# Decoder stack: attention layers, quantised feed-forward layers, low-rank adapters, layer normalisation

A Trainium2 kernel in raw Bass, and a series of changes to it. Each change is traced through the code, then its result is given.

Five engine streams run one decoder over 8 token tiles of 128 rows, and semaphores alone order them. SP loads weight codes into a two-slot buffer `codes`; the scalar engine and GPSIMD each turn a tile of codes into four rows of `line`, the vector engine joins the rows into `w`, and GPSIMD scales the result. The tensor engine multiplies into eight PSUM banks, which the vector and scalar engines read back. A last feed-forward part, with semaphores named `t_...`, casts its codes straight into `w` and counts each finished half tile of gate-times-up products on `t_h`. Several semaphores are primed by the vector engine at the start, so that the first passes over a two-slot buffer need no special case.

## The inputs

The reference program's inputs, by name, type and shape:

~~~text
x: float32 [8, 128, 512]
ctx_4096: float32 [8, 128, 512]
L0_attn_Wqk_w: float32 [128, 512]
L0_attn_Wqk_b: float32 [128]
L0_attn_Wv_w: float32 [64, 512]
L0_attn_Wv_b: float32 [64]
L0_attn_Wo_w: float32 [512, 64]
L0_attn_Wo_b: float32 [512]
L0_ffn_W: float32 [512, 512]
L0_ffn_b: float32 [512]
L0_ffn_A: float32 [64, 512]
L0_ffn_B: float32 [512, 64]
L0_ffn_gate_w: float32 [4, 512]
L0_ffn_gate_b: float32 [4]
L1_attn_codes_attn: int32 [4, 512, 512]
L1_attn_scales_attn: float32 [4, 512, 8]
L1_attn_codes_gu: int32 [2, 1792, 512]
L1_attn_scales_gu: float32 [2, 1792, 8]
L1_attn_codes_down: int32 [512, 1792]
L1_attn_scales_down: float32 [512, 28]
L1_attn_lora_A_h: float32 [6, 16, 512]
L1_attn_lora_A_down: float32 [16, 1792]
L1_attn_lora_B_attn: float32 [4, 512, 16]
L1_attn_lora_B_gu: float32 [2, 1792, 16]
L1_attn_lora_B_down: float32 [512, 16]
L1_xattn_Wq: float32 [512, 512]
L1_xattn_bq: float32 [512]
L1_xattn_Wk: float32 [512, 512]
L1_xattn_bk: float32 [512]
L1_ffn_gate_t: int32 [1792, 512]
L1_ffn_up_t: int32 [1792, 512]
L1_ffn_down_t: int32 [512, 1792]
L1_ffn_gate_s: float32 [1792]
L1_ffn_up_s: float32 [1792]
L1_ffn_down_s: float32 [512]
~~~

## The kernel

This version passes the check below. Parts that the changes do not touch are left out, as marked.

~~~python
from contextlib import ExitStack
import numpy as np
import concourse.bass as bass
from concourse import mybir
F32 = mybir.dt.float32
I32 = mybir.dt.int32
ALU = mybir.AluOpType
ACT = mybir.ActivationFunctionType
AX = mybir.AxisListType
P = 128
NT = 8
T = NT * P
D = 512
KD = D // P
FF = 1792
NF = FF // P
HEADS, HD = 8, 8
NQ = 4
QR = P // NQ
RANKS = (8, 16, 32, 64)
RMAX = RANKS[-1]
NR = len(RANKS)
R1 = 16
BLOCK = 64
NB = D // BLOCK
CH = 1024
TG = T // 512
LN_EPS = 1e-5
# ... lines 29 to 33 left out
    def near(v, n):
        out, up, down = [v], v, v
        for _ in range(n):
            up, down = np.nextafter(up, np.float32(np.inf)), np.nextafter(down, np.float32(-np.inf))
            out += [up, down]
        return out
# ... lines 40 to 57 left out
LINES = _lines()
NEG, POS = (0, 1, 2, 3), (4, 5, 6, 7)
DQ = 7
C_QKV, C_O, C_GU, C_DN = 0, 6, 8, 8 + NF
C_END = C_DN + NF
def decoder_kernel(nc, i, out):
    ctx = ExitStack()
    with ctx:
        def sb(name, shape, dt=F32):
            return ctx.enter_context(nc.sbuf_tensor(name, shape, dt))
        def sem(name):
            return ctx.enter_context(nc.semaphore(name))
# ... lines 70 to 105 left out
        def early(n):
            at[0] += n
            return arena[:, at[0] - n:at[0]]
# ... lines 109 to 130 left out
        def heads(n):
            at[0] += n
            return fold_flat[:, at[0] - n:at[0]]
# ... lines 134 to 146 left out
        bank = [ctx.enter_context(nc.psum_tensor(f"bank{n}", [P, 512], F32)) for n in range(2)]
        heads_ps = ctx.enter_context(nc.psum_tensor("bank2345", [P, 4, 512], F32))
        bank += [heads_ps[:, n, :] for n in range(4)]
        bank += [ctx.enter_context(nc.psum_tensor(f"bank{n}", [P, 512], F32)) for n in (6, 7)]
        gu_fold = heads_ps[:, 2:4, :].rearrange("p b c -> p (b c)")
        in_x = [sem(f"in_x{n}") for n in range(4)]
        in_qk, in_v, in_bias, in_xn, in_wo0 = sem("in_qk"), sem("in_v"), sem("in_bias"), sem("in_xn"), sem("in_wo0")
        in_ffn0, in_lora = sem("in_ffn0"), sem("in_lora")
        in_ctx = [sem(f"in_ctx{n}") for n in range(2)]
# ... lines 156 to 171 left out
        xt_ps, xt_ready = sem("xt_ps"), sem("xt_ready")
        qkv_ps, qk_ready, v_ready = sem("qkv_ps"), sem("qk_ready"), sem("v_ready")
        s_ps, max_ready, max_ps, aug_ready, sT_ps, p_ready = (sem(n) for n in ("s_ps", "max_ready", "max_ps", "aug_ready", "sT_ps", "p_ready"))
        pv_ps, att_ready, attT_ps, attT_ready, o_ps = (sem(n) for n in ("pv_ps", "att_ready", "attT_ps", "attT_ready", "o_ps"))
# ... lines 176 to 181 left out
        x_ps, x_max, x_exp, xpT_ps, xpT_ready, xo_ps = (sem(n) for n in ("x_ps", "x_max", "x_exp", "xpT_ps", "xpT_ready", "xo_ps"))
        t_cast, t_gate_ps, t_up_ps, t_sil, t_h, t_gu_used = (sem(n) for n in ("t_cast", "t_gate_ps", "t_up_ps", "t_sil", "t_h", "t_gu_used"))
        t_dcast, t_hu, t_used, t_d_ps = (sem(n) for n in ("t_dcast", "t_hu", "t_used", "t_d_ps"))
        out_done = sem("out_done")
        pool_seen, sp_seen = sem("pool_seen"), sem("sp_seen")
        block = ctx.enter_context(nc.Block())
        def codes_landed(eng, c, i):
            if isinstance(c, int) and c < C_O:
                eng.wait_ge(in_codes[c % 2], 16 * (c // 2 + 1))
            elif isinstance(c, int) and c < C_GU:
                eng.wait_ge(in_codes[c % 2], 16 * (C_O // 2) + 48)
        @block.sync
        def _(sp):
            sp.dma_start(wqkT, i["wqkT"]).then_inc(in_qk, 16)
            for n in range(4):
                sp.dma_start(xT[:, :, 2 * n * P:2 * (n + 1) * P], i["xT"][:, :, 2 * n * P:2 * (n + 1) * P]).then_inc(in_x[n], 16)
                if n == 0:
                    sp.dma_start(wvT, i["wvT"]).then_inc(in_v, 16)
                    sp.dma_start(qk_b[:, :], i["qk_b"]).then_inc(in_bias, 16)
                    sp.dma_start(v_b[:, :], i["v_b"].partition_broadcast(P)).then_inc(in_bias, 16)
                    sp.dma_start(g_b[:, :], i["g_b"].partition_broadcast(P)).then_inc(in_bias, 16)
                    sp.dma_start(s_qkv[:, :], i["s_qkv"]).then_inc(in_bias, 16)
                    sp.dma_start(q_b[:, :], i["q_b"]).then_inc(in_bias, 16)
                    sp.dma_start(k_b[:, :], i["k_b"]).then_inc(in_bias, 16)
                    for c in range(2):
                        sp.dma_start(codes[:, c, :], i["c_qkv"][c]).then_inc(in_codes[c], 16)
            sp.dma_start(x[:, :, :], i["x"]).then_inc(in_xn, 16)
            sp.dma_start(wo0[0:65, :], i["wo0"]).then_inc(in_wo0, 16)
            for n in range(2):
                sp.dma_start(ctx_r[:, n, :], i["ctx"][:, n, :]).then_inc(in_ctx[n], 16)
                sp.dma_start(ctxT_r[:, n, :, :], i["ctxT"][:, :, n * P:(n + 1) * P]).then_inc(in_ctx[n], 16)
            sp.dma_start(w0T, i["w0T"]).then_inc(in_ffn0, 16)
            sp.dma_start(agT, i["agT"]).then_inc(in_ffn0, 16)
            sp.dma_start(bT0[0:RMAX + 1, :], i["bT0"]).then_inc(in_ffn0, 16)
            for dst, name in ((aT_3[0:3 * R1, :], "a_3"), (bT_3[0:3 * R1, :], "bT_3"), (aT_o[0:R1, :], "a_o"), (bT_o[0:R1, :], "bT_o"),
                              (a_g[:, :], "a_g"), (a_u[:, :], "a_u"), (bT_d[:, :], "bT_d"), (a_d, "a_d")):
                sp.dma_start(dst, i[name]).then_inc(in_lora, 16)
            sp.dma_start(ds[:, :], i["ds"].partition_broadcast(P)).then_inc(in_ds, 16)
            def slot_free(c):
                sp.wait_ge(neg_ready, 4 * (c - 1))
                sp.wait_ge(pos_ready, 4 * (c - 1))
                sp.wait_ge(scaled, c - 1)
                if not isinstance(c, int):
                    sp.sem_inc(sp_seen, 1)
            for c in range(2, C_GU):
                slot_free(c)
                if c < C_O:
                    sp.dma_start(codes[:, c % 2, :], i["c_qkv"][c]).then_inc(in_codes[c % 2], 16)
                else:
                    sp.dma_start(codes[:, c % 2, :], i["c_o"][c - C_O]).then_inc(in_codes[c % 2], 16)
                    for half in range(2):
                        sp.dma_start(scales[half * BLOCK:(half + 1) * BLOCK, c % 2, :],
                                     i["s_o"][c - C_O, half:half + 1, :].partition_broadcast(BLOCK)).then_inc(in_codes[c % 2], 16)
            for b in range(2, NT):
                sp.wait_ge(cx_ps, b - 1)
                sp.dma_start(ctx_r[:, b % 2, :], i["ctx"][:, b, :]).then_inc(in_ctx[b % 2], 16)
                sp.dma_start(ctxT_r[:, b % 2, :, :], i["ctxT"][:, :, b * P:(b + 1) * P]).then_inc(in_ctx[b % 2], 16)
            with sp.Fori(0, NF // 2) as n:
                for s in range(2):
                    j = 2 * n + s
                    slot_free(C_GU + j)
                    sp.wait_ge(folded, j + 1)
                    sp.sem_inc(sp_seen, 1)
                    sp.dma_start(codes[:, s, :], i["c_gu"][bass.ds(j, 1), :, :].rearrange("o p c -> (o p) c")).then_inc(in_gu[s], 16)
                    for half in range(2):
                        sp.dma_start(scales[half * BLOCK:(half + 1) * BLOCK, s, :],
                                     i["s_gu"][bass.ds(j, 1), half, :].partition_broadcast(BLOCK).rearrange("p o c -> p (o c)")).then_inc(in_gu[s], 16)
                    sp.dma_start(b_gu[:, s, :, :], i["bT_gu"][bass.ds(j, 1), :, :, :].rearrange("o r g c -> (o r) g c")).then_inc(in_gu[s], 16)
            with sp.Fori(0, NF // 2) as n:
                for s in range(2):
                    j = 2 * n + s
                    slot_free(C_DN + j)
                    sp.dma_start(codes[:, s, 0:D], i["c_dn"][bass.ds(j, 1), :, :].rearrange("o p c -> (o p) c")).then_inc(in_dn[s], 16)
                    for half in range(2):
                        sp.dma_start(scales[half * BLOCK:(half + 1) * BLOCK, s, 0:D],
                                     i["s_dn"][bass.ds(j, 1), half, :].partition_broadcast(BLOCK).rearrange("p o c -> p (o c)")).then_inc(in_dn[s], 16)
            sp.wait_ge(d_ps, 1)
            sp.wait_ge(hu_ready, NF)
            sp.dma_start(ctxT1, i["ctxT"]).then_inc(in_ctx1, 16)
            sp.dma_start(wkT1, i["wkT1"]).then_inc(in_w1, 16)
            sp.dma_start(wqT1, i["wqT1"]).then_inc(in_w1, 16)
            sp.dma_start(ctx1, i["ctx"]).then_inc(in_ctx1, 16)
            sp.wait_ge(neg_ready, 4 * C_END)
            sp.wait_ge(pos_ready, 4 * C_END)
            with sp.Fori(0, NF // 2) as n:
                for s in range(2):
                    j = 2 * n + s
                    sp.wait_ge(t_h, 2 * j + 2)
                    sp.sem_inc(sp_seen, 1)
                    sp.wait_ge(t_cast, j + 1)
                    sp.sem_inc(sp_seen, 1)
                    sp.dma_start(codes[:, s, :], i["t_gu"][bass.ds(j, 1), :, :].rearrange("o p c -> (o p) c")).then_inc(in_tgu[s], 16)
                    sp.dma_start(ff_s[:, s, :], i["ts_gu"][bass.ds(j, 1), :, :].rearrange("o p c -> (o p) c")).then_inc(in_tgu[s], 16)
            sp.wait_ge(t_cast, NF + 2)
            with sp.Fori(0, NF // 2) as n:
                for s in range(2):
                    j = 2 * n + s
                    sp.wait_ge(t_dcast, j + 1)
                    sp.sem_inc(sp_seen, 1)
                    sp.dma_start(codes[:, s, 0:D], i["t_dn"][bass.ds(j, 1), :, :].rearrange("o p c -> (o p) c")).then_inc(in_tdn[s], 16)
            for b in range(NT):
                sp.wait_ge(ln_done, 5 * NT + b + 1)
                sp.dma_start(out[b, :, :], x[:, b, :]).then_inc(out_done, 16)
            sp.wait_ge(out_done, 16 * NT)
        @block.tensor
        def _(pe):
            def transpose_tile(b, src, dst):
                for k in range(KD):
                    last = pe.transpose(dst[:, k * P:(k + 1) * P], src[:, k * P:(k + 1) * P], ident[:, :])
                last.then_inc(xt_ps, 1)
            def qkv(b):
                if b == 0:
                    pe.wait_ge(in_qk, 16)
                    pe.wait_ge(in_v, 16)
                if b % 2 == 0:
                    pe.wait_ge(in_x[b // 2], 16)
                if b >= 1:
                    pe.wait_ge(qk_ready, b)
                    pe.wait_ge(v_ready, b)
                if b >= 2:
                    pe.wait_ge(att_ready, b - 1)
                t = slice(b * P, (b + 1) * P)
                for c in range(4):
                    for k in range(KD):
                        pe.matmul(bank[0][:, c * P:(c + 1) * P], wqkT[:, k, c * P:(c + 1) * P], xT[:, k, t],
                                  start=(k == 0), stop=(k == KD - 1))
                for k in range(KD):
                    last = pe.matmul(bank[1][:, 0:64], xT[:, k, t], wvT[:, k, :], start=(k == 0), stop=(k == KD - 1))
                last.then_inc(qkv_ps, 1)
            def scores(b):
                pe.wait_ge(qk_ready, b + 1)
                if b >= 1:
                    pe.wait_ge(p_ready, b)
                for a in range(2):
                    for j in range(NQ):
                        q = slice(QR * j, QR * (j + 1))
                        last = pe.matmul(bank[2 + j][:, a * P:(a + 1) * P], qk[q, b % 2, a, :], qk[q, b % 2, 2 + a, :],
                                         start=True, stop=True)
                last.then_inc(s_ps, 1)
            def max_rows(b):
                pe.wait_ge(max_ready, b + 1)
                if b >= 2:
                    pe.wait_ge(ln_sum, b - 1)
                for a in range(2):
                    last = pe.transpose(bank[7][:, a * P:(a + 1) * P], mz[:, a, :], ident[:, :])
                last.then_inc(max_ps, 1)
            def scores_T(b):
                pe.wait_ge(aug_ready, b + 1)
                for a in range(2):
                    for j in range(NQ):
                        q = slice(QR * j, QR * (j + 1))
                        last = pe.matmul(bank[2 + j][:, a * P:(a + 1) * P], qk[q, b % 2, 2 + a, :], q_aug[q, a, :],
                                         start=True, stop=True)
                last.then_inc(sT_ps, 1)
            def heads_out(b):
                pe.wait_ge(p_ready, b + 1)
                pe.wait_ge(v_ready, min(b + 2, NT))
                for h in range(HEADS):
                    last = pe.matmul(bank[1][:, h * (HD + 1):(h + 1) * (HD + 1)], pT[:, b % 2, h % NQ, h // NQ, :],
                                     v1[:, b % 2, h, :], start=True, stop=True)
                last.then_inc(pv_ps, 1)
            def heads_T(b):
                pe.wait_ge(att_ready, b + 1)
                if b >= 1:
                    pe.wait_ge(xt_ready, b)
                pe.transpose(bank[6][0:64, 0:P], att[:, b % 2, :], ident[:, :]).then_inc(attT_ps, 1)
            def o_proj(b):
                pe.wait_ge(attT_ready, b + 1)
                if b == 0:
                    pe.wait_ge(in_wo0, 16)
                pe.matmul(bank[7][:, :], attT[0:65, b % 2, :], wo0[0:65, :], start=True, stop=True).then_inc(o_ps, 1)
            def x_T(layer, b, n=6):
                pe.wait_ge(ln_done, layer * NT + b + 1)
                if n == 6 and layer:
                    pe.wait_ge(xt_ready, layer * NT + b)
                transpose_tile(b, x[:, b, :], bank[n])
# ... lines 358 to 377 left out
            def sims(b):
                pe.wait_ge(xt_ready, b + 1)
                pe.wait_ge(in_ctx[b % 2], 32 * (b // 2 + 1))
                if b >= 2:
                    pe.wait_ge(sim_exp, b - 1)
                for k in range(KD):
                    last = pe.matmul(bank[2 + b % 2][:, 0:P], xT[:, k, b * P:(b + 1) * P], ctxT_r[:, b % 2, k, :],
                                     start=(k == 0), stop=(k == KD - 1))
                last.then_inc(sim_ps, 1)
            def context(b):
                pe.wait_ge(sim_p, b + 1)
                if b >= 2:
                    pe.wait_ge(ln_sum, NT + b - 1)
                pe.matmul(bank[4 + b % 2][:, :], prob[:, b % 2, :], ctx_r[:, b % 2, :], start=True, stop=True).then_inc(cx_ps, 1)
# ... lines 392 to 412 left out
            def lora_T(b):
                pe.wait_ge(lm_ready, b + 1)
                if b >= 1:
                    pe.wait_ge(lmT_ready, b)
                pe.transpose(bank[7][0:RMAX, 0:P], lm[:, b % 2, :], ident[:, :]).then_inc(lm_ps, 1)
            def lora_out(b):
                pe.wait_ge(lmT_ready, b + 1)
                pe.matmul(bank[2 + b % 2][:, :], lmT[:, b % 2, :], bT0[0:RMAX + 1, :], start=False, stop=True).then_inc(f0_ps, 1)
# ... lines 421 to 458 left out
            def gu_lora(s, n):
                pe.wait_ge(in_gu[s], 64 * (n + 1))
                for k in range(KD):
                    for g, a in ((0, a_g), (1, a_u)):
                        c = (2 * k + g) * P
                        last = pe.matmul(gu_fold[:, c:c + P], a[:, k * P:(k + 1) * P], b_gu[:, s, g, :], start=True, stop=True)
                last.then_inc(folded, 1)
            def gu_tile(s, j):
                pe.wait_ge(w_ready, j + 1)
                for tg in range(TG):
                    pe.wait_ge(h_ready, 2 * j + tg + 1)
                    for g, done in ((0, gate_ps), (1, up_ps)):
                        for k in range(KD):
                            c = (2 * k + g) * P
                            last = pe.matmul(bank[2 * g + tg][:, :], w[:, s, c:c + P], xT[:, k, tg * 512:(tg + 1) * 512],
                                             start=(k == 0), stop=(k == KD - 1))
                        last.then_inc(done, 1)
# ... lines 476 to 489 left out
            def down_tile(s, j, w_sem, w_n, h_sem, h_n, used, first, last_one, done):
                pe.wait_ge(w_sem, w_n)
                pe.wait_ge(h_sem, h_n)
                for b in range(NT):
                    last = pe.matmul(bank[b][:, :], h_use[:, s, b * P:(b + 1) * P], w[:, s, 0:D], start=first, stop=last_one)
                last.then_inc(used, 1)
                if last_one:
                    return last
# ... lines 498 to 507 left out
            def project(wT, src, n):
                for c in range(KD):
                    for tg in range(TG):
                        m = n + c * TG + tg
                        if m >= 4:
                            pe.wait_ge(pj_ready, m - 3)
                        for k in range(KD):
                            last = pe.matmul(bank[m % 4][:, :], wT[:, k, c * P:(c + 1) * P], src[:, k, tg * 512:(tg + 1) * 512],
                                             start=(k == 0), stop=(k == KD - 1))
                        last.then_inc(pj_ps, 1)
# ... lines 518 to 521 left out
            project(wqT1, xT, KD * TG)
            pe.wait_ge(pj_ready, 2 * KD * TG)
            def x_scores(b):
                if b >= 2:
                    pe.wait_ge(x_exp, b - 1)
                for k in range(KD):
                    last = pe.matmul(bank[4 + b % 2][:, 0:P], qT1[:, k, b * P:(b + 1) * P], kT1[:, k, b * P:(b + 1) * P],
                                     start=(k == 0), stop=(k == KD - 1))
                last.then_inc(x_ps, 1)
            def x_probT(b):
                pe.wait_ge(x_exp, b + 1)
                if b >= 2:
                    pe.wait_ge(xpT_ready, b - 1)
                pe.transpose(bank[2 + b % 2][:, 0:P], prob[:, b % 2, :], ident[:, :]).then_inc(xpT_ps, 1)
            def x_out(b):
                pe.wait_ge(xpT_ready, b + 1)
                if b >= 2:
                    pe.wait_ge(ln_sum, 4 * NT + b - 1)
                pe.matmul(bank[b % 2][:, :], probT[:, b % 2, :], ctx1[:, b, :], start=True, stop=True).then_inc(xo_ps, 1)
            for t in range(NT + 2):
                if t < NT:
                    x_scores(t)
                if t >= 2:
                    x_T(4, t - 2)
                if 1 <= t <= NT:
                    x_probT(t - 1)
                    x_out(t - 1)
            def t_gu_tile(s, j):
                pe.wait_ge(t_cast, j + 3)
                for tg in range(TG):
                    pe.wait_ge(t_h, 2 * j + tg + 3)
                    for g, done in ((0, t_gate_ps), (1, t_up_ps)):
                        for k in range(KD):
                            c = (2 * k + g) * P
                            last = pe.matmul(bank[2 * g + tg][:, :], w[:, s, c:c + P], xT[:, k, tg * 512:(tg + 1) * 512],
                                             start=(k == 0), stop=(k == KD - 1))
                        last.then_inc(done, 1)
            pe.wait_ge(xt_ready, 6 * NT)
            with pe.Fori(0, NF // 2) as n:
                for s in range(2):
                    t_gu_tile(s, 2 * n + s)
            pe.wait_ge(t_h, 2 * NF + 4)
            down_tile(0, 0, t_dcast, 3, t_hu, 1, t_used, True, False, None)
            down_tile(1, 1, t_dcast, 4, t_hu, 2, t_used, False, False, None)
            with pe.Fori(1, NF // 2 - 1) as n:
                for s in range(2):
                    down_tile(s, None, t_dcast, 2 * n + s + 3, t_hu, 2 * n + s + 1, t_used, False, False, None)
            down_tile(0, NF - 2, t_dcast, NF + 1, t_hu, NF - 1, t_used, False, False, None)
            down_tile(1, NF - 1, t_dcast, NF + 2, t_hu, NF, t_d_ps, False, True, None)
        @block.scalar
        def _(act):
            def neg_lines(c, slot, n, e=CH):
                for line_n, freed in ((1, 1), (2, 3), (3, 5), (0, 7)):
                    if not (isinstance(c, int) and c == 0):
                        act.wait_ge(joined, DQ * (c - 1) + freed)
                    a, b = LINES[line_n]
                    nc.scalar.activation(line[:, line_n, 0:e], codes[:, slot, 0:e], ACT.Copy, bias=b, scale=a).then_inc(neg_ready, 1)
            def early_lines(c):
                codes_landed(act, c, None)
                neg_lines(c, c % 2, None)
            def gu_lines(s, n):
                act.wait_ge(in_gu[s], 64 * (n + 1))
                neg_lines(C_GU + 2 * n + s, s, n)
            def dn_lines(s, n):
                act.wait_ge(in_dn[s], 48 * (n + 1))
                neg_lines(C_DN + 2 * n + s, s, n, D)
            def x_T_out(m, n=6):
                act.wait_ge(xt_ps, m + 1)
                b = m % NT
                nc.scalar.activation(xT[:, :, b * P:(b + 1) * P], bank[n][:, :].rearrange("p (k t) -> p k t", k=KD),
                                     ACT.Copy).then_inc(xt_ready, 1)
            early_lines(0)
# ... lines 594 to 628 left out
                nc.scalar.activation(mT[:, c, :], bank[2 + c][:, :], ACT.Copy, scale=1.0 / 3.0).then_inc(m_ready, 1)
            gu_lines(0, 0)
            for b in range(NT):
                x_T_out(3 * NT + b)
            act.wait_ge(af_ps, 2 * KD)
            for j in range(NF):
                act.wait_ge(fold_ready, j + 1)
                nc.scalar.activation(fold[:, j, :], bank[4 + j % 2][:, :], ACT.Copy).then_inc(fold_kept, 1)
            def silu(j):
                for tg in range(TG):
                    act.wait_ge(gate_ps, 2 * j + tg + 1)
                    act.wait_ge(h_ready, 2 * j + tg + 1)
                    nc.scalar.activation(sil[:, tg, :], bank[tg][:, :], ACT.Silu).then_inc(sil_ready, 1)
            with act.Fori(0, NF // 2 - 1) as n:
                gu_lines(1, n)
                silu(2 * n)
                gu_lines(0, n + 1)
                silu(2 * n + 1)
            gu_lines(1, NF // 2 - 1)
            silu(NF - 2)
            dn_lines(0, 0)
            silu(NF - 1)
            def h_copy(s, j, n_free):
                if n_free is not None:
                    act.wait_ge(hu_used, n_free)
                nc.scalar.activation(h_use[:, s, :], hT[:, bass.ds(j, 1), :].rearrange("p o t -> p (o t)"), ACT.Copy).then_inc(hu_ready, 1)
            dn_lines(1, 0)
            act.wait_ge(h_ready, 2 * NF + 2)
            act.wait_ge(fold_ready, NF)
            h_copy(0, 0, None)
            h_copy(1, 1, None)
            with act.Fori(1, NF // 2) as n:
                for s in range(2):
                    dn_lines(s, n)
                    h_copy(s, 2 * n + s, 2 * n + s - 1)
            for b in range(NT):
                x_T_out(4 * NT + b, n=b)
            for m in range(2 * KD * TG):
                act.wait_ge(pj_ps, m + 1)
                if m == 0:
                    act.wait_ge(joined, DQ * C_END)
                c, tg = (m % (KD * TG)) // TG, m % TG
                dst, bias = (kT1, k_b) if m < KD * TG else (qT1, q_b)
                nc.scalar.activation(dst[:, c, tg * 512:(tg + 1) * 512], bank[m % 4][:, :], ACT.Identity,
                                     bias=bias[:, c:c + 1]).then_inc(pj_ready, 1)
            for t in range(NT + 2):
                if t < NT:
                    act.wait_ge(x_max, t + 1)
                    if t >= 2:
                        act.wait_ge(xpT_ps, t - 1)
                    nc.scalar.activation(prob[:, t % 2, :], bank[4 + t % 2][:, 0:P], ACT.Exp, bias=small[:, t % 2, 0:1],
                                         scale=float(D) ** -0.5, accum_out=small[:, t % 2, 1:2]).then_inc(x_exp, 1)
                if t >= 2:
                    x_T_out(5 * NT + t - 2)
                if 1 <= t <= NT:
                    act.wait_ge(xpT_ps, t)
                    if t >= 3:
                        act.wait_ge(xo_ps, t - 2)
                    nc.scalar.activation(probT[:, (t - 1) % 2, :], bank[2 + (t - 1) % 2][:, 0:P], ACT.Copy).then_inc(xpT_ready, 1)
            def t_gu_cast(s, n, free):
                act.wait_ge(in_tgu[s], 32 * (n + 1))
                if free is not None:
                    act.wait_ge(t_up_ps, free)
                nc.scalar.activation(w[:, s, :], codes[:, s, :], ACT.Copy).then_inc(t_cast, 1)
            def t_silu(s, j):
                for tg in range(TG):
                    act.wait_ge(t_gate_ps, 2 * j + tg + 1)
                    act.wait_ge(t_h, 2 * j + tg + 3)
                    nc.scalar.activation(sil[:, tg, :], bank[tg][:, :], ACT.Silu, scale=ff_s[:, s, 0:1]).then_inc(t_sil, 1)
            act.wait_ge(hu_used, NF - 1)
            act.wait_ge(d_ps, 1)
            t_gu_cast(0, 0, None)
            t_gu_cast(1, 0, None)
            with act.Fori(0, NF // 2 - 1) as n:
                t_silu(0, 2 * n)
                t_gu_cast(0, n + 1, 4 * n + 2)
                t_silu(1, 2 * n + 1)
                t_gu_cast(1, n + 1, 4 * n + 4)
            t_silu(0, NF - 2)
            t_silu(1, NF - 1)
            def t_dn(s, j, n, free):
                act.wait_ge(in_tdn[s], 16 * (n + 1))
                if free is not None:
                    act.wait_ge(t_used, free)
                nc.scalar.activation(w[:, s, 0:D], codes[:, s, 0:D], ACT.Copy).then_inc(t_dcast, 1)
                nc.scalar.activation(h_use[:, s, :], hT[:, bass.ds(j, 1), :].rearrange("p o t -> p (o t)"), ACT.Copy).then_inc(t_hu, 1)
            act.wait_ge(t_up_ps, 2 * NF)
            act.wait_ge(t_h, 2 * NF + 4)
            t_dn(0, 0, 0, None)
            t_dn(1, 1, 0, None)
            with act.Fori(1, NF // 2) as n:
                for s in range(2):
                    t_dn(s, 2 * n + s, n, 2 * n + s - 1)
        @block.gpsimd
        def _(pool):
            steps = [0]
            def link(ins):
                steps[0] += 1
                ins.then_inc(pool_step, 1)
                pool.wait_ge(pool_step, steps[0])
            link(nc.gpsimd.memset(ident[:, :], 0.0))
            nc.gpsimd.affine_select(out=ident[:, :], in_=ident[:, :], compare_op=ALU.not_equal, fill=1.0, base=0,
                                    pattern=[[-1, P]], channel_multiplier=1).then_inc(ident_ready, 1)
            link(nc.gpsimd.memset(minus_half[:, :], -0.5))
            def pos_lines(c, slot, e=CH):
                for line_n, freed in ((5, 2), (6, 4), (7, 6), (4, 7)):
                    if not (isinstance(c, int) and c == 0):
                        pool.wait_ge(joined, DQ * (c - 1) + freed)
                    if not isinstance(c, int):
                        pool.sem_inc(pool_seen, 1)
                    a, b = LINES[line_n]
                    nc.gpsimd.tensor_scalar(line[:, line_n, 0:e], codes[:, slot, 0:e], a, b, ALU.mult, ALU.add).then_inc(pos_ready, 1)
            def early_lines(c):
                codes_landed(pool, c, None)
                pos_lines(c, c % 2)
            def gu_lines(s, n):
                pool.wait_ge(in_gu[s], 64 * (n + 1))
                pos_lines(C_GU + 2 * n + s, s)
            def dn_lines(s, n):
                pool.wait_ge(in_dn[s], 48 * (n + 1))
                pos_lines(C_DN + 2 * n + s, s, D)
            def scale(c, s, e=CH):
                pool.wait_ge(joined, DQ * (c + 1))
                nc.gpsimd.tensor_tensor(w[:, s, 0:e], w[:, s, 0:e], scales[:, s, 0:e], ALU.mult).then_inc(scaled, 1)
# ... lines 753 to 768 left out
            def rstd_of(m):
                pool.wait_ge(ln_stats, m + 1)
                link(nc.gpsimd.tensor_scalar(rstd[:, m % 2, 0:1], mv[:, m % 2, 1:2], LN_EPS, None, ALU.add))
                nc.gpsimd.tensor_tensor(rstd[:, m % 2, 1:2], rstd[:, m % 2, 0:1], minus_half[:, :], ALU.pow).then_inc(ln_rstd, 1)
# ... lines 773 to 789 left out
            scale(C_DN - 2, 0)
            dn_lines(0, 0)
            scale(C_DN - 1, 1)
            with pool.Fori(0, NF // 2 - 1) as n:
                dn_lines(1, n)
                scale(C_DN + 2 * n, 0, D)
                dn_lines(0, n + 1)
                scale(C_DN + 2 * n + 1, 1, D)
            dn_lines(1, NF // 2 - 1)
            scale(C_END - 2, 0, D)
            scale(C_END - 1, 1, D)
# ... lines 801 to 803 left out
        def _(dve):
            steps = [0]
            def link(ins):
                steps[0] += 1
                ins.then_inc(dve_step, 1)
                dve.wait_ge(dve_step, steps[0])
            def join(c, s, e=CH):
                def L(n):
                    return line[:, n, 0:e]
# ... lines 813 to 824 left out
                dve.wait_ge(joined, base + 4)
                nc.vector.tensor_tensor(L(4), L(4), L(7), ALU.max).then_inc(joined, 1)
                dve.wait_ge(joined, base + 6)
                nc.vector.scalar_tensor_tensor(w[:, s, 0:e], L(4), 0.0, L(0), ALU.max, ALU.add).then_inc(joined, 1)
            def add_attention(c):
                if 2 <= c < C_O:
                    dve.wait_ge(scaled, c + 1)
                    half = c % 2
                    dst = wsum[:, 2 * half:2 * half + 2, :].rearrange("p j c -> p (j c)")
                    link(nc.vector.tensor_tensor(dst, dst, w[:, c % 2, :], ALU.add))
            def ln_head(m, add):
                b, s = m % NT, m % 2
                if m >= 2:
                    dve.wait_ge(ln_done, m - 1)
                add(rbuf[:, s, :], x[:, b, :])
                dve.wait_ge(ln_sum, m + 1)
                link(nc.vector.bn_stats(st[:, s, :], rbuf[:, s, :]))
                nc.vector.bn_aggr(mv[:, s, :], st[:, s, :]).then_inc(ln_stats, 1)
            def ln_tail(m):
                b, s = m % NT, m % 2
                dve.wait_ge(ln_rstd, m + 1)
                nc.vector.tensor_scalar(x[:, b, :], rbuf[:, s, :], mv[:, s, 0:1], rstd[:, s, 1:2],
                                        ALU.subtract, ALU.mult).then_inc(ln_done, 1)
            def plus(n):
                return lambda r, xb: nc.vector.tensor_tensor(r, xb, bank[n][:, :], ALU.add).then_inc(ln_sum, 1)
            nc.vector.memset(attT[64:65, :, :], 1.0)
            nc.vector.memset(lmT[64:65, :, :], 1.0)
            nc.vector.memset(mz[:, :, :], 0.0)
            nc.vector.memset(v1[:, :, :, HD:HD + 1], 1.0).then_inc(consts, 1)
            nc.vector.sem_inc(h_ready, 2)
            nc.vector.sem_inc(t_h, 4)
            nc.vector.sem_inc(t_cast, 2)
            nc.vector.sem_inc(t_dcast, 2)
            nc.vector.sem_inc(folded, 2)
            dve.wait_ge(consts, 1)
            def qkv_out(b):
                dve.wait_ge(qkv_ps, b + 1)
                if b >= 2:
                    dve.wait_ge(sT_ps, b - 1)
                    dve.wait_ge(pv_ps, b - 1)
                if b == 0:
                    dve.wait_ge(in_bias, 16 * 6)
                nc.vector.tensor_tensor(qk[:, b % 2, :, :], bank[0][:, :].rearrange("p (c t) -> p c t", c=4),
                                        qk_b[:, :].unsqueeze(2).to_broadcast([P, 4, P]), ALU.add).then_inc(qk_ready, 1)
                nc.vector.tensor_tensor(v1[:, b % 2, :, 0:HD], bank[1][:, 0:64].rearrange("p (h e) -> p h e", h=HEADS),
                                        v_b[:, :].rearrange("p (h e) -> p h e", h=HEADS), ALU.add).then_inc(v_ready, 1)
            def row_max(b):
                dve.wait_ge(s_ps, b + 1)
                s = b % 2
                link(nc.vector.tensor_reduce(small[:, s, 0:8].rearrange("p (j a) -> p j a", j=NQ),
                                             heads_ps[:, :, 0:2 * P].rearrange("p j (a k) -> p j a k", a=2), AX.X, ALU.max))
                if b >= 1:
                    dve.wait_ge(max_ps, b)
                nc.vector.tensor_scalar(mz[:, :, :].rearrange("p a (j r) -> p a j r", j=NQ)[:, :, :, HD],
                                        small[:, s, 0:8].rearrange("p (j a) -> p a j", j=NQ), -1.0, None, ALU.mult).then_inc(max_ready, 1)
            def augment(b):
                dve.wait_ge(max_ps, b + 1)
                if b >= 1:
                    dve.wait_ge(sT_ps, b)
                nc.vector.tensor_tensor(q_aug, qk[:, b % 2, 0:2, :], bank[7][:, 0:2 * P].rearrange("p (a t) -> p a t", a=2),
                                        ALU.add).then_inc(aug_ready, 1)
            def normalise_heads(b):
                dve.wait_ge(pv_ps, b + 1)
                s = b % 2
                o = bank[1][:, 0:HEADS * (HD + 1)].rearrange("p (h e) -> p h e", h=HEADS)
                link(nc.vector.reciprocal(small[:, s, 8:16], o[:, :, HD]))
                link(nc.vector.tensor_scalar(small[:, s, 16:24], small[:, s, 8:16], float(D // HEADS) ** -0.5, None, ALU.mult))
                if b >= 2:
                    dve.wait_ge(attT_ps, b - 1)
                nc.vector.tensor_tensor(att[:, s, :].rearrange("p (h e) -> p h e", h=HEADS), o[:, :, 0:HD],
                                        small[:, s, 16:24].unsqueeze(2).to_broadcast([P, HEADS, HD]), ALU.mult).then_inc(att_ready, 1)
# ... lines 896 to 973 left out
            def gu_add(c, s, j):
                dve.wait_ge(scaled, c + 1)
                dve.wait_ge(folded, j + 3)
                nc.vector.tensor_tensor(w[:, s, :], w[:, s, :], gu_fold, ALU.add).then_inc(w_ready, 1)
            def hidden(j):
                for tg in range(TG):
                    dve.wait_ge(sil_ready, 2 * j + tg + 1)
                    dve.wait_ge(up_ps, 2 * j + tg + 1)
                    nc.vector.tensor_tensor(hT[:, bass.ds(j, 1), tg * 512:(tg + 1) * 512].rearrange("p o t -> p (o t)"),
                                            sil[:, tg, :], bank[2 + tg][:, :], ALU.mult).then_inc(h_ready, 1)
            def slot_multiplied(j):
                dve.wait_ge(up_ps, 2 * j + 2)
# ... lines 986 to 1002 left out
            def dn_add(c, s, j):
                dve.wait_ge(scaled, c + 1)
                nc.vector.tensor_tensor(w[:, s, 0:D], w[:, s, 0:D], fold[:, bass.ds(j, 1), :].rearrange("p o c -> p (o c)"),
                                        ALU.add).then_inc(w_ready, 1)
# ... lines 1007 to 1036 left out
            with dve.Fori(0, NF // 2) as n:
                for s in range(2):
                    j = 2 * n + s
                    for tg in range(TG):
                        dve.wait_ge(t_sil, 2 * j + tg + 1)
                        dve.wait_ge(t_up_ps, 2 * j + tg + 1)
                        nc.vector.scalar_tensor_tensor(hT[:, bass.ds(j, 1), tg * 512:(tg + 1) * 512].rearrange("p o t -> p (o t)"),
                                                       bank[2 + tg][:, :], ff_s[:, s, 1:2], sil[:, tg, :],
                                                       ALU.mult, ALU.mult).then_inc(t_h, 1)
            dve.wait_ge(t_d_ps, 1)
            dve.wait_ge(in_ds, 16)
            for b in range(NT):
                m = 5 * NT + b
                def scaled_sum(r, xb):
                    link(nc.vector.tensor_tensor(r, bank[b][:, :], ds[:, :], ALU.mult))
                    nc.vector.tensor_tensor(r, r, xb, ALU.add).then_inc(ln_sum, 1)
# ... lines 1053 to 1061 left out
    def rows(m, n=P):
        return c(m.reshape(-1, n, m.shape[-1]).transpose(1, 0, 2))
# ... lines 1064 to 1071 left out
    def pairs(m):
        return c(m.reshape(2, 2, P, m.shape[-1]).transpose(0, 2, 1, 3).reshape(2, P, -1))
    def wide(g, u):
        m = np.stack([g, u]).reshape(2, NF, P, KD, P)
        return c(m.transpose(1, 4, 3, 0, 2).reshape(NF, P, KD * 2 * P))
# ... lines 1077 to 1100 left out
def kernel(**inputs):
    import concourse.bacc as bacc
    from concourse.bass_utils import run_bass_kernel_spmd
    nc = bacc.Bacc("TRN2", target_bir_lowering=False, num_devices=1)
    arrays, aps = {}, {}
    for name, a in layout(inputs).items():
        arrays[f"in_{name}"] = a
        aps[name] = nc.dram_tensor(f"in_{name}", a.shape, mybir.dt.from_np(a.dtype), kind="ExternalInput").ap()
    out = nc.dram_tensor("out", (NT, P, D), F32, kind="ExternalOutput").ap()
    decoder_kernel(nc, aps, out)
    r = run_bass_kernel_spmd(nc, [arrays], core_ids=[0])
    return r.results[0]["out"]
~~~

## The check

Each version is built for the chip and then run in the instruction-level simulator with its race detector on. The run must end, and the outputs must be finite and agree with the reference within bounds. A version can fail by a data race (a PSUM bank conflict among them), a semaphore race, a deadlock, NaN or inf, wrong values, a read of memory that it has not written, or a refusal by the build. The simulator fills memory that was never written with NaN and refuses most reads of bytes that still belong to an earlier tile.

## Change 1, to the kernel above

~~~diff
--- before.py
+++ after.py
@@ -297,7 +297,6 @@
                     pe.wait_ge(in_x[b // 2], 16)
                 if b >= 1:
                     pe.wait_ge(qk_ready, b)
-                    pe.wait_ge(v_ready, b)
                 if b >= 2:
                     pe.wait_ge(att_ready, b - 1)
                 t = slice(b * P, (b + 1) * P)
@@ -656,6 +655,7 @@
             act.wait_ge(h_ready, 2 * NF + 2)
             act.wait_ge(fold_ready, NF)
             h_copy(0, 0, None)
+            dn_lines(1, 0)
             h_copy(1, 1, None)
             with act.Fori(1, NF // 2) as n:
                 for s in range(2):
~~~

The change removes the wait on `v_ready` from `qkv` on the tensor engine and adds a second `dn_lines(1, 0)` on the scalar engine, between the first two `h_copy` calls. Two things are to be checked: whether `qkv_out` has read `bank[1][:, 0:64]` before the next `qkv` writes it, and whether `neg_ready` still counts four finished `line` rows per tile for its waiters.

`qkv_out(b)` makes two vector adds: the first reads `bank[0]` and raises `qk_ready`, the second reads `bank[1][:, 0:64]` and raises `v_ready`. In `qkv(1)` the one wait left is `pe.wait_ge(qk_ready, b)`, since `in_x` is awaited for even b and `att_ready` from b = 2. `qk_ready` reaches 1 when the first add ends, with the second still to finish. The tensor engine then issues 16 matmuls into `bank[0]` and goes on to `bank[1][:, 0:64]`, and no wait left in `qkv` tells it that the second add has read that region. The write and the read share bank and partitions, unordered. The Trainium skill's PSUM page says such a meeting raises a collision error and can corrupt the read, so a chip is exposed too.

The added `dn_lines(1, 0)` is a second fault: it lifts `neg_ready` from 96 to 100, which `slot_free(26)` takes for tile 24's rows. It stands behind `act.wait_ge(h_ready, 2 * NF + 2)`, the feed-forward products, so the bank conflict in the first attention is met first.

Verdict: it fails with a data race.

Result: the version failed with a data race.

~~~text
PsumBankConflict: PSUM bank conflict (core 0): PE WRITE(bank1) and the earlier DVE READ(bank1) both use PSUM bank 1, partitions 0-31, and nothing orders them: the earlier instruction is DVE instruction #6 and engine PE is only synchronized with DVE instructions through #5. Two engines may not access one 2048-byte PSUM bank within the same 32-partition quadrant at the same time, reads included and whether or not their bytes overlap (here partitions 0-127 on DVE and 0-127 on PE): the bank is one single-ported RAM per partition and the hardware does not arbitrate. On trn2 the NEFF runs to completion and NRT reports TRAINIUM_NC_ERROR_TYPE_PSUM_COLLISION (NRT_EXEC_COMPLETED_WITH_ERR, code 1004), a colliding read can return corrupted data and a colliding Activation or DVE write is mostly dropped; measured for every pairing of a PE write, an Activation read or write and a DVE read or write in one block, clean across quadrants and across banks. Order the two with a semaphore wait, or put them on different banks. (neuron-cc's scheduler fences such pairs, in a pass concourse does not run; Tile serializes the accesses to each PSUM bank.)
[cut]
~~~

## Change 2, to the kernel above

~~~diff
--- before.py
+++ after.py
@@ -693,7 +693,7 @@
             def t_silu(s, j):
                 for tg in range(TG):
                     act.wait_ge(t_gate_ps, 2 * j + tg + 1)
-                    act.wait_ge(t_h, 2 * j + tg + 3)
+                    act.wait_ge(t_h, 2 * j + tg + 1)
                     nc.scalar.activation(sil[:, tg, :], bank[tg][:, :], ACT.Silu, scale=ff_s[:, s, 0:1]).then_inc(t_sil, 1)
             act.wait_ge(hu_used, NF - 1)
             act.wait_ge(d_ps, 1)
~~~

The change lowers the target of the `t_h` wait in `t_silu` from `2 * j + tg + 3` to `2 * j + tg + 1`. Two things are to be checked: whether the vector engine has read the previous tile's `sil[:, tg, :]` before `t_silu` overwrites it, and whether the `t_gate_ps` count that `t_silu` awaits is reached only after `t_gu_tile` has passed its own `t_h` wait.

`sil[:, tg, :]` is written by `t_silu` and read by the vector engine's `scalar_tensor_tensor`, which then adds one to `t_h`. `t_h` is primed with 4, so the target 2 * j + tg + 1 leaves 2 * j + tg - 3 products, ending with tile j - 2. The read that must be over is tile j - 1's, which brings `t_h` to 2 * j + tg + 3. The lowered wait alone does not cover it. At j = 0 the old and the new target are both met by the priming.

`t_gu_tile` keeps `pe.wait_ge(t_h, 2 * j + tg + 3)` ahead of the gate matmuls for the same j and tg, and the last of these four matmuls raises `t_gate_ps` to 2 * j + tg + 1. `t_silu` waits for exactly that count. For j = 1 and tg = 0, `t_gate_ps >= 3` needs matmuls issued after `t_h >= 5`: four primed plus the product of tile 0 that read `sil[:, 0, :]`. Product, `t_h`, matmul, `t_gate_ps`, activation form a chain that puts each overwrite after the read.

Verdict: it passes the check.

Result: the version passed the check.

## Change 3, on top of change 2

~~~diff
--- before.py
+++ after.py
@@ -852,7 +852,7 @@
             nc.vector.memset(mz[:, :, :], 0.0)
             nc.vector.memset(v1[:, :, :, HD:HD + 1], 1.0).then_inc(consts, 1)
             nc.vector.sem_inc(h_ready, 2)
-            nc.vector.sem_inc(t_h, 4)
+            nc.vector.sem_inc(t_h, 2)
             nc.vector.sem_inc(t_cast, 2)
             nc.vector.sem_inc(t_dcast, 2)
             nc.vector.sem_inc(folded, 2)
~~~

The change primes `t_h` with 2 instead of 4 and leaves every wait on it as it stands. Two things are to be checked: whether each `t_h` target in `t_gu_tile` can be reached by increments that do not depend on the matmuls behind that wait, and whether the total count on `t_h` reaches the `2 * NF + 4` awaited by the tensor and scalar engines.

`t_h` now starts at 2, and each `scalar_tensor_tensor` product adds one. `t_gu_tile` at j = 0 and tg = 0 passes `t_cast >= 3`, two primed plus `t_gu_cast(0, 0, None)`, and then waits for `t_h >= 3`. The third count is the first product. That product waits for `t_up_ps >= 1`, raised by the up matmuls behind this very wait. The tensor engine waits for the vector engine and the vector engine for the tensor engine.

SP closes a second circle. For j = 0 its target of 2 is met, but for j = 1 it needs `t_h >= 4` before loading `codes[:, 1, :]`. `in_tgu[1]` therefore never reaches 32, the scalar engine stops in `t_gu_cast(1, 0, None)`, and its first `t_silu`, which the product also needs through `t_sil >= 1`, is not issued.

The full count would be 2 + 28 = 30, while `2 * NF + 4` is 32. Those waits are a further fault, but they stand after the loops, so the machine halts earlier, with `t_h` at 2.

Verdict: it deadlocks.

Result: the version deadlocked.

~~~text
DeadlockException: Deadlock detected!
simulate(): machine quiescent with 50 timeline(s) still parked — deadlock:
  core 0 I-1845: parked on DeviceAcquire { device: Engine { engine: PE, component: WAIT_STAGE }, role: OTHER, parts: DeviceParts { mask: 65535, mode: 0 } }
  core 0 I-1845: parked on SemWait { wait: SyncWait { sync_type: semaphore, id: 196, ant_name: Some("t_h"), wait_mode: sem_ge_reg, wait_value: None, wait_reg: Some("PE_tmp_1842") }, receive_overhead_ns: 29 }
  core 0 I-1846: parked on DeviceAcquire { device: Engine { engine: PE, component: WAIT_STAGE }, role: OTHER, parts: DeviceParts { mask: 65535, mode: 0 } }
  core 0 I-1847: parked on DeviceAcquire { device: Engine { engine: PE, component: WAIT_STAGE }, role: OTHER, parts: DeviceParts { mask: 65535, mode: 0 } }
[cut]
~~~

## Change 4, on top of change 2

~~~diff
--- before.py
+++ after.py
@@ -656,6 +656,7 @@
             act.wait_ge(h_ready, 2 * NF + 2)
             act.wait_ge(fold_ready, NF)
             h_copy(0, 0, None)
+            dn_lines(1, 0)
             h_copy(1, 1, None)
             with act.Fori(1, NF // 2) as n:
                 for s in range(2):
~~~

The change adds a second call of `dn_lines(1, 0)` on the scalar engine, between `h_copy(0, 0, None)` and `h_copy(1, 1, None)`. Two things are to be checked: whether `join` has finished with each row of `line` before the added activations write it, and whether `neg_ready` still counts four finished rows per tile for `slot_free` and its other waiters.

The added call has c = C_DN + 1 = 23, so its targets on `joined` are 7 * 22 plus 1, 3, 5 and 7. The first `dn_lines(1, 0)` already met them, and they stand for the join of tile 22. The call rewrites rows 1, 2, 3 and 0 on spent waits.

`neg_ready` counts four rows per tile, so tile 23 ends at 96. The added rows are counts 97 to 100, which `slot_free(26)` takes for tile 24's: a real fault on a chip. That wait also needs `scaled` at 25, a later event, so another place is met first.

The loop's `dn_lines(0, 1)` has c = 24 and writes `line[:, 1, 0:e]` after `joined >= 162`, the first join step of tile 23, whose rows are counts 93 to 96. The added write of row 1, count 97, lies outside it. Only issue order separates the two writes. The Trainium skill's ScalarE page has back-to-back ACTIVATEs overlapping; with four others between, a chip is not likely to spoil this pair, but the check demands a semaphore: a data race on `line`.

Verdict: it fails with a data race.

Result: the version failed with a data race.

~~~text
RaceCondition: Single-core race (core 0)
WRITE(line) without proper synchronization with prior op WRITE(line) which is Activation instruction #208, but this WRITE is only synchronized with Activation instructions through #206.
Prior Instruction I-2367 : ACT Activation wait:S[joined]>=155 out=[dt.float32@line_set+1024:[[8192, 128], [1, 512]]] in=[dt.int32@codes_set+1024:[[2048, 128], [1, 512]], -0.7853841781616211, 0.1301555633544922, 0] func=ActivationFunctionType.Copy  update:S[neg_ready]++1
Current Instruction I-2394 : ACT Activation wait:S[joined]>=R[Activation_tmp_2391] out=[dt.float32@line_set+1024:[[8192, 128], [1, 512]]] in=[dt.int32@codes_set:[[2048, 128], [1, 512]], -0.7853841781616211, 0.1301555633544922, 0] func=ActivationFunctionType.Copy  update:S[neg_ready]++1
~~~
